# A change to a kernel

A Trainium2 kernel in raw Bass. Each change is traced through the code before it is run; then its result is given, and at the end why.

## The inputs

From the reference program:

~~~python
kernel_name = 'mk_flamingo_gated_d2_seqx_r8_682f0c'
~~~

The reference program's inputs, by name, type and shape:

~~~text
x: float32 [8, 128, 256]
ctx_2048: float32 [8, 128, 256]
g_xattn: float32 [2]
g_ffn: float32 [2]
L0_ffn_base_W: float32 [256, 256]
L0_ffn_router_W: float32 [32, 256]
L0_ffn_A: float32 [64, 256]
L0_ffn_B: float32 [256, 64]
L0_ffn_biases: float32 [64]
L1_xattn_ssm_kernel: float32 [16, 256]
L1_xattn_D: float32 [16]
L1_ffn_W1: float32 [8, 256, 512]
L1_ffn_b1: float32 [8, 512]
L1_ffn_W2: float32 [8, 512, 512]
L1_ffn_b2: float32 [8, 512]
L1_ffn_W3: float32 [8, 512, 256]
L1_ffn_b3: float32 [8, 256]
L1_ffn_Wg: float32 [256, 8]
L1_ffn_bg: float32 [8]
~~~

## The kernel

This version passes the check below. Parts that the changes do not touch are left out, as marked.

~~~python
from contextlib import ExitStack
import concourse.bass as bass
from concourse import mybir
F32 = mybir.dt.float32
F32R = mybir.dt.float32r
BF16 = mybir.dt.bfloat16
I32 = mybir.dt.int32
U32 = mybir.dt.uint32
ALU = mybir.AluOpType
ACT = mybir.ActivationFunctionType
AX = mybir.AxisListType
P = 128
EPS = 1e-5
MASKED = -1e30
TAKEN = -3e38
def flamingo_two_layers(nc, x, ctx_2048, ctx_t, ctx_t_rev, g_xattn, g_ffn, lora_w, lora_bt, lora_biases,
                        ssm_kernel, ssm_d, w1, w2, w3, b1, b2, b3, wg, bg, head_halves, out):
    NB, S, DM = x.shape
    assert S == P and DM == 2 * P
    NH, HD = 16, DM // 16
    G = 4
    NG = NH // G
    NR = lora_biases.shape[0]
    NRT = NR // 2
    TOP = 8
    CH = ssm_d.shape[0]
    CD = P // CH
    L = DM
    NE, _, HF = w1.shape
    KF = HF // P
    NT = (2 * NB * S - NE) // P + NE
    SCALING = 2
    OH = 32
    sorted_x = nc.dram_tensor("sorted_x", [NT * P, DM], F32, kind="Internal").ap()
    sorted_y = nc.dram_tensor("sorted_y", [NT * P, DM], F32, kind="Internal").ap()
    kernels = nc.dram_tensor("kernels", [CH, P - 1 + L], F32, kind="Internal").ap()
    with ExitStack() as ctx:
        def sb(name, shape, dt=F32):
            return ctx.enter_context(nc.sbuf_tensor(name, shape, dt))
        def sem(name):
            return ctx.enter_context(nc.semaphore(name))
        X = sb("X", [P, NB, DM])
        HN = sb("HN", [P, NB, DM])
# ... lines 44 to 50 left out
        anti = sb("anti", [P, P])
        causal = sb("causal", [P, G, P], BF16)
        before = sb("before", [P, P], BF16)
        ones = sb("ones", [P, P], BF16)
        halves = sb("halves", [P, 2])
        gates = sb("gates", [P, 4])
# ... lines 57 to 104 left out
        HT = sb("HT", [P, NB, 2, P])
        with ExitStack() as room:
            def sa(name, shape, dt=F32):
                return room.enter_context(nc.sbuf_tensor(name, shape, dt))
            C = sa("C", [P, NB, DM])
# ... lines 110 to 121 left out
        with ExitStack() as room:
            def sl(name, shape, dt=F32):
                return room.enter_context(nc.sbuf_tensor(name, shape, dt))
            LW = sl("LW", [P, 2, NRT + NR + DM])
            LB = sl("LB", [NR, DM])
# ... lines 127 to 135 left out
        with ExitStack() as room:
            def sc_(name, shape, dt=F32):
                return room.enter_context(nc.sbuf_tensor(name, shape, dt))
            kp = sc_("kp", [CH, P - 1 + L])
            dcol = sc_("dcol", [CH, 1])
            CT = sc_("CT", [P, 2, NB, P])
            QT = sc_("QT", [P, 2, NB, P])
            us = [sc_(f"us{p}", [P, L]) for p in range(2)]
            kv = [sc_(f"kv{p}", [P, 2, NB, CD * CD]) for p in range(2)]
            z = [sc_(f"z{p}", [P, NB, CD * CD]) for p in range(4)]
            YO = sc_("YO", [P, 2, NB, P])
        xg = [sb(f"xg{p}", [P, DM]) for p in range(2)]
        xh = [sb(f"xh{p}", [P, 2, P], F32R) for p in range(2)]
        xl = [sb(f"xl{p}", [P, 2, P], F32R) for p in range(2)]
        a1 = [sb(f"a1{p}", [P, HF]) for p in range(2)]
        a2 = [sb(f"a2{p}", [P, HF]) for p in range(2)]
        h1h = sb("h1h", [P, KF, P], F32R)
        h1l = sb("h1l", [P, KF, P], F32R)
        h2h = sb("h2h", [P, KF, P], F32R)
        h2l = sb("h2l", [P, KF, P], F32R)
        yt = [sb(f"yt{p}", [P, DM]) for p in range(2)]
        gy = [sb(f"gy{p}", [P, 2, DM]) for p in range(2)]
        bank = [ctx.enter_context(nc.psum_tensor(f"bank{i}", [P, 512], F32)) for i in range(8)]
        loaded_x = sem("loaded_x")
        loaded_c = sem("loaded_c")
        loaded_ct = [sem("loaded_ct0"), sem("loaded_ct1")]
        loaded_small = sem("loaded_small")
        loaded_lora = sem("loaded_lora")
        loaded_ctx_rev = sem("loaded_ctx_rev")
        loaded_bias = sem("loaded_bias")
        loaded_b2 = sem("loaded_b2")
        loaded_u = [sem("loaded_u0"), sem("loaded_u1")]
        loaded_w = [sem("loaded_w1"), sem("loaded_w2"), sem("loaded_w3")]
        cleared = sem("cleared")
        consts = sem("consts")
        pool_step = sem("pool_step")
        dve_step = sem("dve_step")
        tanh_done = sem("tanh_done")
        var_done = sem("var_done")
        rstd_done = sem("rstd_done")
        xn_done = sem("xn_done")
        q_turned = sem("q_turned")
        qh_done = sem("qh_done")
        va_done = sem("va_done")
        scores_done = sem("scores_done")
        max_done = sem("max_done")
        shifted = sem("shifted")
        out_step = sem("out_step")
        probs_done = sem("probs_done")
        p_turned = sem("p_turned")
        pt_done = sem("pt_done")
        pv_done = sem("pv_done")
        os_done = sem("os_done")
        o_turned = sem("o_turned")
        attn_done = sem("attn_done")
        stats_done = sem("stats_done")
        normed = sem("normed")
        h_turned = sem("h_turned")
        ht_done = sem("ht_done")
        routed = sem("routed")
        sig_done = sem("sig_done")
        gated = sem("gated")
        g_turned = sem("g_turned")
        mgt_done = sem("mgt_done")
        ffn_done = sem("ffn_done")
        x2_done = sem("x2_done")
        kv_done = sem("kv_done")
        conv_done = sem("conv_done")
        z_done = sem("z_done")
        yo_done = sem("yo_done")
        y_turned = sem("y_turned")
        x3_done = sem("x3_done")
        logits_done = sem("logits_done")
        gexp_done = sem("gexp_done")
        gshift_done = sem("gshift_done")
        chosen_done = sem("chosen_done")
        counted = sem("counted")
        slots_done = sem("slots_done")
        plan_done = sem("plan_done")
        scattered = sem("scattered")
        loaded_xg = [sem("loaded_xg0"), sem("loaded_xg1")]
        x_turned = sem("x_turned")
        xh_done = sem("xh_done")
        xl_done = sem("xl_done")
        l1_done = sem("l1_done")
        l2_done = sem("l2_done")
        l3_done = sem("l3_done")
        a1_done = sem("a1_done")
        a2_done = sem("a2_done")
        g1_done = sem("g1_done")
        g2_done = sem("g2_done")
        h1_turned = sem("h1_turned")
        h2_turned = sem("h2_turned")
        h1h_done = sem("h1h_done")
        h1l_done = sem("h1l_done")
        h2h_done = sem("h2h_done")
        h2l_done = sem("h2l_done")
        y_done = sem("y_done")
        stored_y = [sem("stored_y0"), sem("stored_y1")]
        kernel_row = sem("kernel_row")
        kernels_stored = sem("kernels_stored")
        split_w = [sem("split_w1"), sem("split_w2"), sem("split_w3")]
        gathered = [sem("gathered0"), sem("gathered1")]
        final_done = sem("final_done")
        stored_out = [sem("stored_out0"), sem("stored_out1")]
        CREDIT = 8
        by_dve = (xn_done, shifted, attn_done, z_done, a1_done, a2_done, xl_done, h1l_done, h2l_done, y_done, final_done)
        by_act = (os_done, qh_done, probs_done, pt_done, g1_done, g2_done, xh_done, h1h_done, h2h_done)
        by_pe = (o_turned, q_turned, scores_done, p_turned, pv_done, conv_done, l1_done, l2_done, l3_done, x_turned,
                 h1_turned, h2_turned)
        by_pool = (va_done, kv_done)
        ringed = {s.name for s in by_dve + by_act + by_pe + by_pool}
        def of(s, n):
            assert s.name in ringed
            return n + CREDIT
        def give_credit(eng, sems):
            for s in sems:
                eng.sem_inc(s, CREDIT)
        GROUPS = NB * NG
        def run_groups(eng, step):
            for t in range(-NG, NG):
                step(t, t % (2 * NG), t // NG)
            with eng.Fori(0, (NB - 2) // 2) as i:
                for q in range(NG, 3 * NG):
                    step(i * 2 * NG + q, q % (2 * NG), i * 2 + q // NG)
            for t in range(GROUPS - NG, GROUPS + NG + 1):
                step(t, t % (2 * NG), t // NG)
        def within(t, n):
            return not isinstance(t, int) or 0 <= t < n
        FULL = 1
        PAIRS = (NT - 4) // 2
        def run_steps(eng, step):
            for t in range(-4, FULL):
                step(t, t % 2, t // 2)
            with eng.Fori(0, PAIRS) as i:
                for q in range(FULL, FULL + 2):
                    step(i * 2 + q, q % 2, i + q // 2)
            for t in range(FULL + 2 * PAIRS, NT + 1):
                step(t, t % 2, t // 2)
        def exists(t):
            return not isinstance(t, int) or 0 <= t < NT
        block = ctx.enter_context(nc.Block())
        def to_all(ap, n):
            return bass.AP(ap.tensor, ap.offset, [[0, P], [1, n]])
        N_SMALL = 7
        N_CLEAR = -(-NT * DM // 2048)
        @block.sync
        def _(sp):
            sp.dma_start(X[:, :, :], x.rearrange("b p d -> p b d")).then_inc(loaded_x, 16)
            sp.dma_start(halves[:, :], head_halves).then_inc(loaded_small, 16)
            sp.dma_start(gates[:, 0:2], to_all(g_xattn, 2)).then_inc(loaded_small, 16)
            sp.dma_start(gates[:, 2:4], to_all(g_ffn, 2)).then_inc(loaded_small, 16)
            sp.dma_start(C[:, :, :], ctx_2048.rearrange("b p d -> p b d")).then_inc(loaded_c, 16)
            sp.dma_start(lbias[:, :], to_all(lora_biases, NR)).then_inc(loaded_small, 16)
            sp.dma_start(bgb[:, :], to_all(bg, NE)).then_inc(loaded_small, 16)
            sp.dma_start(wg_sb[:, :, :], wg.rearrange("(c p) n -> p c n", p=P)).then_inc(loaded_small, 16)
            sp.dma_start(LB[:, :], lora_bt).then_inc(loaded_small, 16)
            with sp.Fori(0, NB // 2) as i:
                for p in range(2):
                    sp.wait_ge(scores_done, of(scores_done, i * 2 * NG + (p * NG - NG)))
                    src = ctx_t[bass.ds(2 * i + p, 1), :, :].rearrange("o (c p) s -> p (o c) s", p=P)
                    sp.dma_start(ct[p][:, :, :], src).then_inc(loaded_ct[p], 16)
            sp.dma_start(LW[:, :, :], lora_w.rearrange("(c p) n -> p c n", p=P)).then_inc(loaded_lora, 16)
            for b in range(NB):
                sp.dma_start(CT[:, :, b, :], ctx_t_rev[b].rearrange("(c p) s -> p c s", p=P)).then_inc(loaded_ctx_rev, 16)
            sp.wait_ge(consts, 1)
            sp.dma_start(kp[:, P - 1:P - 1 + L], ssm_kernel).then_inc(kernel_row, 16)
            sp.dma_start(dcol[:, :], ssm_d.rearrange("(h o) -> h o", o=1)).then_inc(kernel_row, 16)
            rows = sorted_x.rearrange("(t p) d -> p t d", p=P)
            for t in range(0, NT, 2048 // DM):
                n = min(2048 // DM, NT - t)
                sp.dma_start(rows[:, t:t + n, :], zeros[:, 0:n * DM].rearrange("p (t d) -> p t d", d=DM)).then_inc(cleared, 16)
            sp.dma_start(B1[:, :], to_all(b1, NE * HF)).then_inc(loaded_bias, 16)
            sp.dma_start(B3[:, :], to_all(b3, NE * DM)).then_inc(loaded_bias, 16)
            sp.wait_ge(kernel_row, 33)
            sp.dma_start(kernels, kp[:, :]).then_inc(kernels_stored, 16)
            sp.wait_ge(kernels_stored, 16)
            with sp.Fori(0, CH // 2) as i:
                for p in range(2):
                    sp.wait_ge(conv_done, of(conv_done, i * 4 + (2 * p - 2)))
                    src = bass.AP(kernels.tensor, (2 * i + p) * (P - 1 + L), [[1, P], [1, L]])
                    sp.dma_start(us[p][:, :], src).then_inc(loaded_u[p], 16)
            sp.wait_ge(scattered, 16 * 2 * NB)
            def step(t, par, half):
                if exists(t + 4):
                    sp.wait_ge(x_turned, of(x_turned, t + 3))
                    sp.dma_start(xg[par][:, :], sorted_x[bass.ts(t + 4, P), :]).then_inc(loaded_xg[par], 16)
                if exists(t - 1):
                    sp.wait_ge(y_done, of(y_done, t))
                    sp.dma_start(sorted_y[bass.ts(t - 1, P), :], yt[1 - par][:, :]).then_inc(stored_y[1 - par], 16)
            run_steps(sp, step)
            for b in range(NB):
                sp.wait_ge(final_done, of(final_done, b + 1))
                sp.dma_start(out[b], X[:, b, :]).then_inc(stored_out[b % 2], 16)
            for p in range(2):
                sp.wait_ge(stored_out[p], 16 * NB // 2)
        @block.gpsimd
        def _(pool):
            give_credit(pool, by_pool)
            n_after = [0]
            def after(ins):
                n_after[0] += 1
                ins.then_inc(pool_step, 1)
                pool.wait_ge(pool_step, n_after[0])
            pool.memset(kp[:, :], 0.0)
            pool.memset(zeros[:, :], 0.0).then_inc(consts, 1)
            pool.memset(minus_half[:, :], -0.5)
            pool.memset(onesr[:, :], 1.0)
            pool.memset(ident[:, :], 0.0)
            pool.memset(identb[:, :], 0.0)
            pool.memset(causal[:, :, :], 0.0)
            pool.memset(ones[:, :], 1.0)
            for p in range(2):
                pool.memset(va[p][:, :, HD:OH], 0.0)
            after(pool.memset(before[:, :], 1.0))
            for p in range(2):
                pool.memset(va[p][:, :, HD:HD + 1], 1.0)
            pool.affine_select(out=ident[:, :], in_=ident[:, :], compare_op=ALU.not_equal, fill=1.0, base=0,
                               pattern=[[-1, P]], channel_multiplier=1)
            pool.affine_select(out=identb[:, :], in_=identb[:, :], compare_op=ALU.not_equal, fill=1.0, base=0,
                               pattern=[[-1, P]], channel_multiplier=1)
            pool.affine_select(out=causal[:, :, :], in_=causal[:, :, :], compare_op=ALU.is_ge, fill=MASKED, base=0,
                               pattern=[[0, G], [-1, P]], channel_multiplier=1)
            pool.affine_select(out=before[:, :], in_=before[:, :], compare_op=ALU.is_gt, fill=0.0, base=0,
                               pattern=[[1, P]], channel_multiplier=-1)
            pool.iota(iota8[:, :], pattern=[[1, NE]], base=0, channel_multiplier=0)
            pool.iota(iota_rows[:, :], pattern=[[P, NE]], base=0, channel_multiplier=0)
            pool.iota(iotat[:, :], pattern=[[1, 32]], base=-3, channel_multiplier=0).then_inc(consts, 1)
            for raw, w, loaded in ((raw1, w1, loaded_w[0]), (raw2, w2, loaded_w[1]), (raw3, w3, loaded_w[2])):
                pool.dma_start(raw[:, :, :], w[0].rearrange("(c p) n -> p c n", p=P)).then_inc(loaded, 16)
            norms = [0]
            def inverse_deviation():
                for half in range(2):
                    norms[0] += 1
                    tiles = slice(half * NB // 2, (half + 1) * NB // 2)
                    pool.wait_ge(var_done, norms[0])
                    pool.tensor_tensor(rstd[:, tiles], ve[:, tiles], minus_half[:, tiles], ALU.pow).then_inc(rstd_done, 1)
            inverse_deviation()
            parts = ((raw1, s1h, s1l, loaded_w[0], split_w[0]), (raw2, s2h, s2l, loaded_w[1], split_w[1]),
                     (raw3, s3h, s3l, loaded_w[2], split_w[2]))
            def split(e, k):
                raw, high, low, loaded, done = parts[k]
                pool.wait_ge(loaded, (e + 1) * 16)
                pool.tensor_scalar(high[:, e % 2, :, :], raw[:, :, :], 1.0, 1.0, ALU.mult, ALU.mult).then_inc(done, 1)
                pool.wait_ge(done, 2 * e + 1)
                pool.tensor_tensor(low[:, e % 2, :, :], raw[:, :, :], high[:, e % 2, :, :].bitcast(F32),
                                   ALU.subtract).then_inc(done, 1)
                if e + 1 < NE:
                    pool.wait_ge(done, 2 * e + 2)
                    pool.dma_start(raw[:, :, :], (w1, w2, w3)[k][e + 1].rearrange("(c p) n -> p c n", p=P)).then_inc(loaded, 16)
            def values(i, p):
                pool.wait_ge(pv_done, of(pv_done, i * 2 * NG + (p * NG - NG)))
                pool.wait_ge(loaded_c, 16)
                src = C[:, bass.ds(2 * i + p, 1), :].rearrange("p o (h d) -> p (o h) d", d=HD)
                pool.tensor_copy(va[p][:, :, 0:HD], src).then_inc(va_done, 1)
            for p in range(2):
                values(0, p)
            for e in range(2):
                split(e, 0)
                split(e, 2)
            with pool.Fori(1, NB // 2) as i:
                for p in range(2):
                    values(i, p)
            pool.wait_ge(kernel_row, 32)
            pool.tensor_tensor(kp[:, P - 1:P], kp[:, P - 1:P], dcol[:, :], ALU.add).then_inc(kernel_row, 1)
            inverse_deviation()
            def products(i, p):
                pool.wait_ge(conv_done, of(conv_done, i * 4 + (2 * p - 2)))
                for c in range(2):
                    kk = CT[:, c, :, bass.ds((2 * i + p) * CD, CD)]
                    o = kv[p][:, c, :, :].rearrange("p b (i j) -> p b i j", j=CD)
                    shape = [P, NB, CD, CD]
                    pool.tensor_tensor(o, kk.unsqueeze(3).broadcast_to(shape), kk.unsqueeze(2).broadcast_to(shape),
                                       ALU.mult).then_inc(kv_done, 1)
            split(0, 1)
            pool.wait_ge(loaded_ctx_rev, 16 * NB)
            for p in range(2):
                products(0, p)
            split(1, 1)
            inverse_deviation()
            with pool.Fori(1, CH // 2) as i:
                for p in range(2):
                    products(i, p)
            inverse_deviation()
            pool.wait_ge(cleared, 16 * N_CLEAR)
            pool.wait_ge(slots_done, 1)
            for b in range(NB):
                for k in range(2):
                    pool.indirect_dma_start(out=sorted_x, out_offset=bass.IndirectOffsetOnAxis(ap=slot2[:, k, b:b + 1], axis=0),
                                            in_=HN[:, b, :], in_offset=None).then_inc(scattered, 16)
            pool.wait_ge(plan_done, 1)
            for e in range(2, NE):
                last = pool.value_load(tiles_to_i[0:1, e - 2:e - 1], min_val=1, max_val=NT)
                for k, passed in enumerate((l1_done, l2_done, l3_done)):
                    pool.wait_ge(passed, of(passed, last))
                    pool.tensor_tensor(pace[:, :], onesr[:, 0:1], onesr[:, 0:1], ALU.mult)
                    split(e, k)
            for p in range(2):
                pool.wait_ge(stored_y[p], 16 * ((NT + 1 - p) // 2))
            for b in range(NB):
                pool.wait_ge(final_done, of(final_done, b - 1))
                for k in range(2):
                    pool.indirect_dma_start(out=gy[b % 2][:, k, :], out_offset=None, in_=sorted_y,
                                            in_offset=bass.IndirectOffsetOnAxis(ap=slot2[:, k, b:b + 1], axis=0)
                                            ).then_inc(gathered[b % 2], 16)
        @block.tensor
        def _(pe):
            give_credit(pe, by_pe)
            TQ, TO, SB, PTB, OB = bank[0], bank[1], bank[2:4], bank[4:6], bank[6:8]
            pe.wait_ge(consts, 2)
            def step(t, n, b):
                p, r = n // NG, n % NG
                if r == 1 and within(b + 1, NB):
                    pe.wait_ge(xn_done, of(xn_done, b + 2))
                    pe.wait_ge(qh_done, of(qh_done, b * 2 + 2))
                    for c in range(2):
                        last = pe.transpose(TQ[:, c * P:(c + 1) * P], xn[1 - p][:, c * P:(c + 1) * P], ident[:, :])
                    last.then_inc(q_turned, 1)
                if within(t, GROUPS):
                    if r == 0:
                        pe.wait_ge(loaded_ct[p], 16 * (b // 2 + 1) if isinstance(b, int) else b * 8 + (16 - 8 * p))
                        pe.wait_ge(qh_done, of(qh_done, b * 2 + 2))
                    pe.wait_ge(shifted, of(shifted, t - 1))
                    o = SB[n % 2]
                    pe.matmul(o[:, :], identb[:, :], causal[:, :, :].rearrange("p g k -> p (g k)"), start=True, stop=False,
                              skip_group_check=True)
                    for j in range(G):
                        c, odd = j // 2, j % 2
                        last = pe.matmul(o[:, j * P:(j + 1) * P], qh[p][odd][32 * r:32 * r + 32, c, :],
                                         ct[p][32 * r:32 * r + 32, c, :], start=False, stop=(j == G - 1), skip_group_check=True)
                    last.then_inc(scores_done, 1)
                if within(t - 2, GROUPS):
                    pe.wait_ge(probs_done, of(probs_done, t - 1))
                    pe.wait_ge(pt_done, of(pt_done, t - 3))
                    for j in range(G):
                        last = pe.transpose(PTB[n % 2][:, j * P:(j + 1) * P], pr[n % 2][:, j, :], ident[:, :])
                    last.then_inc(p_turned, 1)
                if within(t - 3, GROUPS):
                    m = (n - 3) % (2 * NG)
                    pm, rm = m // NG, m % NG
                    if rm == 0:
                        pe.wait_ge(va_done, of(va_done, b + 1))
                        pe.wait_ge(os_done, of(os_done, b - 1))
                    pe.wait_ge(pt_done, of(pt_done, t - 2))
                    for j in range(G):
                        h = 8 * (j // 2) + 2 * rm + j % 2
                        last = pe.matmul(OB[pm][32 * j:32 * j + 32, rm * P:(rm + 1) * P], va[pm][:, h, :], pt[m % 2][:, j, :],
                                         start=True, stop=True, skip_group_check=True)
                    last.then_inc(pv_done, 1)
                if r == 3 and within(b - 1, NB):
                    pe.wait_ge(os_done, of(os_done, b))
                    pe.wait_ge(attn_done, of(attn_done, b - 1))
                    for k in range(NG):
                        last = pe.transpose(TO[:, k * P:(k + 1) * P], os_[:, k, :], ident[:, :])
                    last.then_inc(o_turned, 1)
            run_groups(pe, step)
            pairs = [0]
            def turn_norm(banks):
                first = 2 * pairs[0]
                for b in range(NB):
                    pe.wait_ge(normed, first + b + 1)
                    if b >= 4 and b % 2 == 0:
                        pe.wait_ge(ht_done, pairs[0] - 1)
                    for c in range(2):
                        last = pe.transpose(banks[(b // 2) % 2][:, (2 * (b % 2) + c) * P:(2 * (b % 2) + c + 1) * P],
                                            HN[:, b, c * P:(c + 1) * P], ident[:, :])
                    if b % 2:
                        pairs[0] += 1
                        last.then_inc(h_turned, 1)
            turn_norm(bank[0:2])
            pe.wait_ge(loaded_lora, 16)
            pe.wait_ge(loaded_small, 16 * N_SMALL)
            pe.wait_ge(attn_done, of(attn_done, NB))
            NW = NRT + NR
            for b in range(NB):
                if b % 2 == 0:
                    pe.wait_ge(ht_done, b // 2 + 1)
                for c in range(2):
                    last = pe.matmul(bank[2 + b // 4][:, (b % 4) * P:(b % 4) * P + NW], HT[:, b, c, :], LW[:, c, 0:NW],
                                     start=(c == 0), stop=(c == 1), skip_group_check=True)
                if b % 4 == 3:
                    last.then_inc(routed, 1)
            for b in range(NB):
                o = bank[4 + b // 2][:, (b % 2) * DM:(b % 2 + 1) * DM]
                for c in range(2):
                    pe.matmul(o, HT[:, b, c, :], LW[:, c, NW:NW + DM], start=(b % 2 == 0 and c == 0), stop=False,
                              skip_group_check=True)
            for b in range(NB):
                pe.wait_ge(gated, b + 1)
# ... lines 525 to 527 left out
            for b in range(NB):
                o = bank[4 + b // 2][:, (b % 2) * DM:(b % 2 + 1) * DM]
                if b % 4 == 0:
                    pe.wait_ge(mgt_done, b // 4 + 1)
                last = pe.matmul(o, mgT[:, b, :], LB[:, :], start=False, stop=True, skip_group_check=True)
                if b % 2:
                    last.then_inc(ffn_done, 1)
            YB = bank[2:6]
            def convolve(i, p):
                pe.wait_ge(loaded_u[p], i * 16 + 16)
                for c in range(2):
# ... lines 539 to 543 left out
                    if c == 0:
                        last = pe.matmul(o, us[p][:, 0:P], rhs[:, 0, :], start=True, stop=True)
                    else:
                        pe.matmul(o, us[p][:, P:2 * P], rhs[:, 0, :], start=True, stop=False)
                        last = pe.matmul(o, us[p][:, 0:P], rhs[:, 1, :], start=False, stop=True)
                    last.then_inc(conv_done, 1)
            convolve(0, 0)
            pe.wait_ge(x2_done, NB // 2)
            convolve(0, 1)
            turn_norm(bank[0:2])
            with pe.Fori(1, CH // 2) as i:
                for p in range(2):
                    convolve(i, p)
            pe.wait_ge(yo_done, 1)
            for b in range(NB):
                if b >= 4:
                    pe.wait_ge(x3_done, b - 3)
                for c in range(2):
                    last = pe.transpose(bank[b % 4][:, c * P:(c + 1) * P], YO[:, c, b, :], ident[:, :])
                last.then_inc(y_turned, 1)
            turn_norm(bank[4:6])
            for b in range(NB):
                if b % 2 == 0:
                    pe.wait_ge(ht_done, 8 + b // 2 + 1)
                for c in range(2):
                    last = pe.matmul(bank[6][:, b * NE:(b + 1) * NE], HT[:, b, c, :], wg_sb[:, c, :],
                                     start=(c == 0), stop=(c == 1), skip_group_check=True)
            last.then_inc(logits_done, 1)
            pe.wait_ge(chosen_done, 1)
            pe.matmul(bank[7][:, 0:NB * NE], before[:, :], chosen[:, :, :].rearrange("p b e -> p (b e)"), start=True,
                      stop=False, skip_group_check=True)
            for b in range(NB - 1):
                for b2 in range(b + 1, NB):
                    pe.matmul(bank[7][:, b2 * NE:(b2 + 1) * NE], ones[:, :], chosen[:, b, :],
                              start=False, stop=(b == NB - 2), skip_group_check=True)
            for b in range(NB):
                last = pe.matmul(bank[4][:, 0:NE], ones[:, :], chosen[:, b, :], start=(b == 0), stop=(b == NB - 1))
            last.then_inc(counted, 1)
            pe.wait_ge(plan_done, 1)
            def experts(t):
                v = pe.value_load(step_e[0:1, bass.ds(t + 2, 1)], min_val=0, max_val=NE ** 3 - 1)
                return {-1: v % NE, 1: (v // NE) % NE, 2: v // (NE * NE)}
            def layer(e, k, o, high, low, w_high, w_low, n_k, done):
                pe.wait_ge(split_w[k], e * 2 + 2)
                for j in range(n_k):
                    for m, (a, w) in enumerate(((high, w_high), (high, w_low), (low, w_high))):
                        last = pe.matmul(o, a[:, j, :], w[:, bass.ds(e % 2, 1), j, :].rearrange("p o n -> p (o n)"),
                                         start=(j == 0 and m == 0), stop=(j == n_k - 1 and m == 2))
                last.then_inc(done, 1)
            def turn(o, src, n_k, done):
                for j in range(n_k):
                    last = pe.transpose(o[:, j * P:(j + 1) * P], src[:, j * P:(j + 1) * P], ident[:, :])
                last.then_inc(done, 1)
            def step(t, par, half):
                e = experts(t) if not isinstance(t, int) or t >= -2 else {}
                if exists(t - 1):
                    pe.wait_ge(h2h_done, of(h2h_done, t))
                    pe.wait_ge(h2l_done, of(h2l_done, t))
                    pe.wait_ge(y_done, of(y_done, t - 1))
                    layer(e[-1], 2, bank[5][:, 0:DM], h2h, h2l, s3h, s3l, KF, l3_done)
                if exists(t + 1):
                    pe.wait_ge(g1_done, of(g1_done, t + 2))
                    pe.wait_ge(h1l_done, of(h1l_done, t + 1))
                    turn(bank[1], a1[1 - par], KF, h1_turned)
                if exists(t):
                    pe.wait_ge(g2_done, of(g2_done, t + 1))
                    pe.wait_ge(h2l_done, of(h2l_done, t))
                    turn(bank[2], a2[par], KF, h2_turned)
                if exists(t + 2):
                    pe.wait_ge(xh_done, of(xh_done, t + 3))
                    pe.wait_ge(xl_done, of(xl_done, t + 3))
                    pe.wait_ge(a1_done, of(a1_done, t + 2))
                    layer(e[2], 0, bank[3][:, :], xh[par], xl[par], s1h, s1l, 2, l1_done)
                if exists(t + 3):
                    pe.wait_ge(loaded_xg[1 - par], 16 * (half + (par + 3) // 2 + 1))
                    pe.wait_ge(xl_done, of(xl_done, t + 3))
                    turn(bank[0], xg[1 - par], 2, x_turned)
                if exists(t + 1):
                    pe.wait_ge(h1h_done, of(h1h_done, t + 2))
                    pe.wait_ge(h1l_done, of(h1l_done, t + 2))
                    pe.wait_ge(a2_done, of(a2_done, t + 1))
                    layer(e[1], 1, bank[4][:, :], h1h, h1l, s2h, s2l, KF, l2_done)
            run_steps(pe, step)
        @block.scalar
        def _(act):
            give_credit(act, by_act)
            act.wait_ge(loaded_small, 16 * N_SMALL)
            act.activation(tg[:, :], gates[:, :], ACT.Tanh).then_inc(tanh_done, 1)
            def step(t, n, b):
                p, r = n // NG, n % NG
                if within(t, GROUPS):
                    act.wait_ge(shifted, of(shifted, t + 1))
                    act.activation(pr[n % 2][:, :, :], pr[n % 2][:, :, :], ACT.Exp).then_inc(probs_done, 1)
                if r == 1 and within(b + 1, NB):
                    act.wait_ge(q_turned, of(q_turned, b + 2))
                    act.wait_ge(scores_done, of(scores_done, b * NG))
                    for odd in range(2):
                        act.activation(qh[1 - p][odd][:, :, :], bank[0][:, 0:DM].rearrange("p (c s) -> p c s", c=2), ACT.Copy,
                                       scale=halves[:, odd:odd + 1]).then_inc(qh_done, 1)
                if within(t - 2, GROUPS):
                    act.wait_ge(p_turned, of(p_turned, t - 1))
                    act.wait_ge(pv_done, of(pv_done, t - 3))
                    act.activation(pt[n % 2][:, :, :], bank[4 + n % 2][:, :].rearrange("p (g s) -> p g s", g=G),
                                   ACT.Copy).then_inc(pt_done, 1)
                if r == 2 and within(b - 1, NB):
                    act.wait_ge(pv_done, of(pv_done, b * NG))
                    act.wait_ge(o_turned, of(o_turned, b - 1))
                    act.activation(os_[:, :, :], bank[6 + (1 - p)][:, :].rearrange("p (r s) -> p r s", r=NG),
                                   ACT.Copy).then_inc(os_done, 1)
            run_groups(act, step)
            copied = [0]
            def copy_turned(banks, dst):
                for k in range(NB // 2):
                    copied[0] += 1
                    act.wait_ge(h_turned, copied[0])
                    act.activation(dst(k), banks[k % 2][:, :].rearrange("p (b c s) -> p b c s", b=2, c=2),
                                   ACT.Copy).then_inc(ht_done, 1)
            copy_turned(bank[0:2], lambda k: HT[:, 2 * k:2 * k + 2, :, :])
            for k in range(2):
                act.wait_ge(routed, k + 1)
                act.activation(sg[:, 4 * k:4 * k + 4, :], bank[2 + k][:, :].rearrange("p (b n) -> p b n", b=4)[:, :, 0:NRT],
                               ACT.Exp, scale=-1.0).then_inc(sig_done, 1)
            for k in range(2):
                act.wait_ge(g_turned, k + 1)
                act.activation(mgT[:, 4 * k:4 * k + 4, :], bank[k][0:NR, :].rearrange("p (b s) -> p b s", b=4),
                               ACT.Copy).then_inc(mgt_done, 1)
            copy_turned(bank[0:2], lambda k: QT[:, :, 2 * k:2 * k + 2, :].rearrange("p c b s -> p b c s"))
            act.wait_ge(x2_done, NB)
            act.dma_start(B2[:, :], to_all(b2, NE * HF)).then_inc(loaded_b2, 16)
            copy_turned(bank[4:6], lambda k: HT[:, 2 * k:2 * k + 2, :, :])
            act.wait_ge(gshift_done, 1)
            act.activation(gl[:, :, :], gl[:, :, :], ACT.Exp).then_inc(gexp_done, 1)
            act.activation(gelu_table[:, :], ones[:, 0:1], ACT.Gelu)
            def step(t, par, half):
                if exists(t):
                    act.wait_ge(a2_done, of(a2_done, t + 1))
                    act.activation(a2[par][:, :], a2[par][:, :], ACT.Gelu).then_inc(g2_done, 1)
                if exists(t + 1):
                    act.wait_ge(h1_turned, of(h1_turned, t + 2))
                    act.wait_ge(l2_done, of(l2_done, t + 1))
                    act.activation(h1h[:, :, :], bank[1][:, :].rearrange("p (k s) -> p k s", k=KF), ACT.Copy).then_inc(h1h_done, 1)
                if exists(t):
                    act.wait_ge(h2_turned, of(h2_turned, t + 1))
                    act.wait_ge(l3_done, of(l3_done, t))
                    act.activation(h2h[:, :, :], bank[2][:, :].rearrange("p (k s) -> p k s", k=KF), ACT.Copy).then_inc(h2h_done, 1)
                if exists(t + 2):
                    act.wait_ge(a1_done, of(a1_done, t + 3))
                    act.activation(a1[par][:, :], a1[par][:, :], ACT.Gelu).then_inc(g1_done, 1)
                if exists(t + 3):
                    act.wait_ge(x_turned, of(x_turned, t + 4))
                    act.wait_ge(l1_done, of(l1_done, t + 2))
                    act.activation(xh[1 - par][:, :, :], bank[0][:, 0:DM].rearrange("p (c s) -> p c s", c=2),
                                   ACT.Copy).then_inc(xh_done, 1)
            run_steps(act, step)
        @block.vector
        def _(dve):
            give_credit(dve, by_dve)
            n_after = [0]
            def after(ins):
                n_after[0] += 1
                ins.then_inc(dve_step, 1)
                dve.wait_ge(dve_step, n_after[0])
            norms = [0]
            halves_of_batches = [range(0, NB // 2), range(NB // 2, NB)]
            def add_up(batches):
                for b in batches:
                    ins = dve.bn_aggr(mv[:, b, :], stats[:, b, :])
                after(ins)
                some = slice(batches[0], batches[-1] + 1)
                dve.tensor_scalar(ve[:, some], mv[:, some, 1], EPS, None, ALU.add).then_inc(var_done, 1)
            def norm(batches):
                norms[0] += 1
                dve.wait_ge(rstd_done, norms[0])
                for b in batches:
                    dve.tensor_scalar(HN[:, b, :], X[:, b, :], mv[:, b, 0:1], rstd[:, b:b + 1], ALU.subtract,
                                      ALU.mult).then_inc(normed, 1)
            def update_and_norm(update, updated):
                for batches in halves_of_batches:
                    for b in batches:
                        update(b)
                    dve.wait_ge(updated, batches[-1] + 1)
                    for b in batches:
                        ins = dve.bn_stats(stats[:, b, :], X[:, b, :])
                    after(ins)
                    add_up(batches)
                for batches in halves_of_batches:
                    norm(batches)
# ... lines 731 to 738 left out
            def step(t, n, b):
                p, r = n // NG, n % NG
                if r == 0 and within(b + 1, NB):
                    dve.wait_ge(q_turned, of(q_turned, b))
                    nb = b + 1
                    dve.tensor_scalar(xn[1 - p][:, :], X[:, bass.ds(nb, 1), :].rearrange("p o d -> p (o d)"),
                                      mv[:, bass.ds(nb, 1), 0:1].rearrange("p o d -> p (o d)"), rstd[:, bass.ds(nb, 1)],
                                      ALU.subtract, ALU.mult).then_inc(xn_done, 1)
                if within(t, GROUPS):
                    dve.wait_ge(scores_done, of(scores_done, t + 1))
                    sg_ = bank[2 + n % 2][:, :].rearrange("p (g k) -> p g k", g=G)
                    dve.tensor_reduce(mx[:, n % 2, :], sg_, AX.X, ALU.max).then_inc(max_done, 1)
                    dve.wait_ge(max_done, t + 1)
                    dve.wait_ge(p_turned, of(p_turned, t - 1))
                    dve.tensor_tensor(pr[n % 2][:, :, :], sg_, mx[:, n % 2, :].unsqueeze(2).broadcast_to([P, G, P]),
                                      ALU.subtract).then_inc(shifted, 1)
                if r == 3 and within(b - 1, NB):
                    def then(k, ins):
                        ins.then_inc(out_step, 1)
                        dve.wait_ge(out_step, (b - 1) * 4 + k)
                    dve.wait_ge(o_turned, of(o_turned, b))
                    o = bank[1][:, :].rearrange("p (r g d) -> p r g d", r=NG, g=G)
                    w = rsum[:, :].rearrange("p (r g) -> p r g", g=G)
                    then(1, dve.reciprocal(w, o[:, :, :, HD]))
                    then(2, dve.tensor_scalar(rsum[:, :], rsum[:, :], tg[:, 0:1], None, ALU.mult))
                    for c in range(2):
                        ins = dve.tensor_tensor(on[:, c * P:(c + 1) * P].rearrange("p (r o d) -> p r o d", o=2, d=HD),
                                                o[:, :, 2 * c:2 * c + 2, 0:HD],
                                                w[:, :, 2 * c:2 * c + 2].unsqueeze(3).broadcast_to([P, NG, 2, HD]), ALU.mult)
                        if c == 0:
                            ins.then_inc(out_step, 1)
                    then(4, ins)
                    xb = X[:, bass.ds(b - 1, 1), :].rearrange("p o d -> p (o d)")
                    dve.tensor_tensor(xb, on[:, :], xb, ALU.add).then_inc(attn_done, 1)
                    dve.wait_ge(attn_done, of(attn_done, b))
                    dve.bn_stats(stats[:, bass.ds(b - 1, 1), :].rearrange("p o d -> p (o d)"), xb).then_inc(stats_done, 1)
# ... lines 775 to 781 left out
            for k, batches in enumerate(halves_of_batches):
                some = slice(batches[0], batches[-1] + 1)
                dve.wait_ge(sig_done, k + 1)
                after(dve.tensor_scalar(sg[:, some, :], sg[:, some, :], 1.0, None, ALU.add))
                ins = dve.reciprocal(sg[:, some, :], sg[:, some, :])
            after(ins)
# ... lines 788 to 797 left out
            after(dve.reciprocal(r8[:, :], s8[:, :]))
            dve.tensor_scalar(r8[:, :], r8[:, :], float(TOP * SCALING), None, ALU.mult)
            after(dve.scalar_tensor_tensor(out=rep[:, :, :], in0=rep[:, :, :], scalar=TAKEN, in1=sc[:, :, :],
                                           op0=ALU.is_equal, op1=ALU.mult))
# ... lines 802 to 805 left out
            def add_ffn(b):
                if b % 2 == 0:
                    dve.wait_ge(ffn_done, b // 2 + 1)
                dve.scalar_tensor_tensor(out=X[:, b, :], in0=bank[4 + b // 2][:, (b % 2) * DM:(b % 2 + 1) * DM],
                                         scalar=tg[:, 2:3], in1=X[:, b, :], op0=ALU.mult, op1=ALU.add).then_inc(x2_done, 1)
# ... lines 811 to 815 left out
            def weigh(i, n):
                p, c = n // 2, n % 2
                cols = bass.ds((2 * i + p) * CD, CD)
                dve.wait_ge(conv_done, of(conv_done, i * 4 + (n + 1)))
                dve.wait_ge(dve_step, i * 4 + (first_sum + n - 3))
                dve.tensor_tensor(z_ij[n], bank[2 + n][:, :].rearrange("p (b i j) -> p b i j", b=NB, j=CD),
                                  QT[:, c, :, cols].unsqueeze(3).broadcast_to(by_ij), ALU.mult).then_inc(z_done, 1)
            def sum_up(i, n):
                p, c = n // 2, n % 2
                cols = bass.ds((2 * i + p) * CD, CD)
                dve.wait_ge(z_done, of(z_done, i * 4 + (n + 1)))
                dve.tensor_reduce(YO[:, c, :, cols], z_ij[n].rearrange("p b i j -> p b j i"), AX.X, ALU.add).then_inc(dve_step, 1)
# ... lines 828 to 842 left out
            def add_hyena(b):
                dve.wait_ge(y_turned, b + 1)
                dve.scalar_tensor_tensor(out=X[:, b, :], in0=bank[b % 4][:, 0:DM], scalar=tg[:, 1:2], in1=X[:, b, :],
                                         op0=ALU.mult, op1=ALU.add).then_inc(x3_done, 1)
# ... lines 847 to 859 left out
            after(ins)
            dve.tensor_scalar(wtok[:, :, :], top8[:, :, 0:2], tg[:, 3:4], None, ALU.mult)
            for b in range(NB):
                ins = dve.max_index(tidx[:, b, :], top8[:, b, :], gl[:, b, :])
# ... lines 864 to 874 left out
            after(dve.tensor_reduce(tiles_of[:, :], over[:, :, :], AX.X, ALU.add))
            after(dve.tensor_scalar(tiles_of[:, :], tiles_of[:, :], 1.0, None, ALU.max))
            after(dve.tensor_tensor_scan(tiles_to[:, :], onesr[:, :], tiles_of[:, :], 0.0, ALU.mult, ALU.add))
            after(dve.tensor_tensor(first_slot[:, :], tiles_to[:, :], tiles_of[:, :], ALU.subtract))
            after(dve.tensor_scalar(first_slot[:, :], first_slot[:, :], float(P), None, ALU.mult))
            after(dve.tensor_tensor(slotf[:, :, :], bank[7][:, 0:NB * NE].rearrange("p (b e) -> p b e", e=NE),
                                    first_slot[:, :].unsqueeze(1).broadcast_to(by_e), ALU.add))
# ... lines 882 to 900 left out
            def bias_at(t, table, n):
                e = dve.value_load(et[0:1, bass.ds(t + 3, 1)], min_val=0, max_val=NE - 1)
                return table[:, bass.ds(e * n, n)]
            def low(dst, src, high_part, done):
                dve.tensor_tensor(dst, src, high_part.bitcast(F32), ALU.subtract).then_inc(done, 1)
            def step(t, par, half):
                if exists(t):
                    bias = bias_at(t, B2, HF)
                    dve.wait_ge(l2_done, of(l2_done, t + 1))
                    dve.wait_ge(h2_turned, of(h2_turned, t - 1))
                    dve.tensor_tensor(a2[par][:, :], bank[4][:, :], bias, ALU.add).then_inc(a2_done, 1)
                if exists(t - 1):
                    bias = bias_at(t - 1, B3, DM)
                    dve.wait_ge(l3_done, of(l3_done, t))
                    dve.wait_ge(stored_y[1 - par], 16 * (half + (par - 1) // 2))
                    dve.tensor_tensor(yt[1 - par][:, :], bank[5][:, 0:DM], bias, ALU.add).then_inc(y_done, 1)
                if exists(t + 1):
                    dve.wait_ge(h1h_done, of(h1h_done, t + 2))
                    dve.wait_ge(l2_done, of(l2_done, t + 1))
                    low(h1l[:, :, :], bank[1][:, :].rearrange("p (k s) -> p k s", k=KF), h1h[:, :, :], h1l_done)
                if exists(t):
                    dve.wait_ge(h2h_done, of(h2h_done, t + 1))
                    dve.wait_ge(l3_done, of(l3_done, t))
                    low(h2l[:, :, :], bank[2][:, :].rearrange("p (k s) -> p k s", k=KF), h2h[:, :, :], h2l_done)
                if exists(t + 2):
                    bias = bias_at(t + 2, B1, HF)
                    dve.wait_ge(l1_done, of(l1_done, t + 3))
                    dve.wait_ge(h1_turned, of(h1_turned, t + 1))
                    dve.tensor_tensor(a1[par][:, :], bank[3][:, :], bias, ALU.add).then_inc(a1_done, 1)
                if exists(t + 3):
                    dve.wait_ge(xh_done, of(xh_done, t + 4))
                    dve.wait_ge(l1_done, of(l1_done, t + 2))
                    low(xl[1 - par][:, :, :], bank[0][:, 0:DM].rearrange("p (c s) -> p c s", c=2), xh[1 - par][:, :, :], xl_done)
# ... lines 934 to 940 left out
def kernel(**inputs):
# ... lines 942 to 975 left out
    for name, v in arrays.items():
        v = np.ascontiguousarray(v)
        feed[f"in_{name}"] = v
        args[name] = nc.dram_tensor(f"in_{name}", v.shape, mybir.dt.from_np(v.dtype), kind="ExternalInput").ap()
    result = nc.dram_tensor("result", a["x"].shape, mybir.dt.float32, kind="ExternalOutput").ap()
# ... lines 981 to 984 left out
~~~

## The check

Each version is built for the chip and then run in the instruction-level simulator with its race detector on. The run must end, and the outputs must be finite and agree with the reference within bounds. A version can fail by a data race, a semaphore race, a deadlock, NaN or inf, wrong values, a read of memory that it has not written, or a refusal by the build. The simulator fills memory that was never written with NaN and refuses most reads of bytes that still belong to an earlier tile.

## Change 1, to the kernel above

~~~diff
--- before.py
+++ after.py
@@ -443,6 +443,10 @@
             give_credit(pe, by_pe)
             TQ, TO, SB, PTB, OB = bank[0], bank[1], bank[2:4], bank[4:6], bank[6:8]
             pe.wait_ge(consts, 2)
+            def warm_up(n, o):
+                for _ in range(n):
+                    pe.matmul(o[:, :], ones[:, :], causal[:, :, :].rearrange("p g k -> p (g k)"), start=True, stop=True)
+            warm_up(13, TO)
             def step(t, n, b):
                 p, r = n // NG, n % NG
                 if r == 1 and within(b + 1, NB):
@@ -623,6 +627,8 @@
                     pe.wait_ge(h1l_done, of(h1l_done, t + 2))
                     pe.wait_ge(a2_done, of(a2_done, t + 1))
                     layer(e[1], 1, bank[4][:, :], h1h, h1l, s2h, s2l, KF, l2_done)
+            pe.wait_ge(scattered, 16 * (2 * NB - 6))
+            warm_up(20, bank[5])
             run_steps(pe, step)
         @block.scalar
         def _(act):
~~~

### Trace

1. Hunks.
 - Hunk 1: adds helper `warm_up(n, o)` on the tensor queue and calls `warm_up(13, TO)` after `pe.wait_ge(consts, 2)`. It reads `ones` [128,128] BF16 and `causal` [128,512] BF16, and writes all of `bank[1]`.
 - Hunk 2: before `run_steps(pe, step)` adds `pe.wait_ge(scattered, 16 * (2 * NB - 6))`, then 20 matmuls into `bank[5]`.

2. Are the operands written before the first call? The gpsimd queue runs `pool.memset(ones[:, :], 1.0)`, then `after(pool.memset(before...))`, then `affine_select` on `causal`, then the iota with `.then_inc(consts, 1)`. The first consts increment is on `zeros`, the second on that last iota. Each Q7 core takes its share in order and completion needs all eight cores, so consts 2 follows both writes. Neither operand is rewritten in the printed lines, and both come from `sb`, so no `room` scope ends their lifetime. Closed by `pe.wait_ge(consts, 2)`.

3. Are the matmuls legal? K=128, M=128, N=512, both operands BF16, output FP32: 512 * 4 = 2048 bytes, one bank. Each has start and stop set, so nothing accumulates between them. The masked entries are -1e30; a column sums at most 127 of them, -1.27e32, finite in FP32. `causal` is already used as a moving operand and `ones` as a stationary one. Legal.

4. Does `bank[1]` collide with another engine? Its first printed vector read follows `dve.wait_ge(o_turned, of(o_turned, b))`, whose increment comes from the transposes into TO. Those follow the warm-up on the tensor queue, where matmuls complete in program order. With `r == 3 and within(b - 1, NB)`, the first is in batch 1, and it overwrites all four 128-column parts. The CREDIT of 8 is added inside `of`, so the credit alone does not satisfy the first read (b=1 waits for 9). Lines 731 to 738 are left out; no verdict rests on them.

5. Does `bank[5]` collide? Its last earlier users:
 - convolution banks 2 to 5, read by `weigh`;
 - `turn_norm(bank[4:6])`, read by `copy_turned(bank[4:6], ...)` on scalar.
 NB is 8, as `ht_done` counts four per turn. The logits loop waits `ht_done` at 8 + b // 2 + 1: 9, 10, 11, 12. Value 12 means the last scalar copy out of bank 5 has completed. `counted` uses bank 4, the prefix counts bank 7. The next bank 5 writer is `layer(e[-1], 2, bank[5]...)`, on the same queue; vector reads it after `l3_done`. Closed by `pe.wait_ge(ht_done, 8 + b // 2 + 1)`.

6. Can the new wait hang? The scatters need `cleared` and `slots_done`. The count they follow comes from `last.then_inc(counted, 1)`, which precedes the wait on the tensor queue, and `plan_done` is already awaited there. Pool issues all 16 scatters before its expert loop that waits on l1_done. Total 16 * 16 = 256, and 160 is reached. No cycle.

7. Which increments meet 160? The loop issues, for b=0..7 and k=0..1, an `indirect_dma_start(...).then_inc(scattered, 16)` with no wait between issues. The first trip can bring 16, the tenth 160, the last 256. Issue order does not give completion order: the Trainium skill's DMA page says nothing orders DMAs across the 16 engines and that two DMAs in flight sharing a semaphore can let a wait below the total pass on a later one's early completions. So 160 may consist of ten whole scatters or parts of up to sixteen.

8. Does another line order those increments? Sync's `sp.wait_ge(scattered, 16 * 2 * NB)` needs all 256, so only one set of increments meets it. The comparable shared counters are also awaited at their totals: `loaded_small` at 16 * 7, `loaded_ctx_rev` at 16 * NB, `cleared` at 16 * N_CLEAR. For `loaded_ct`, the next load is issued after `scores_done`, which follows the consumer's wait. For 160 out of 256 no printed line puts the last six DMAs behind the wait.

9. Does the early pass damage data? The 20 matmuls read only `ones` and `causal`, and the expert steps take rows through `loaded_xg`, issued after sync's full wait. Values stay right; the fault is in the semaphore alone.

10. Weighing: both warm-ups are clean in operands, banks and flags, and no deadlock appears. The one unordered item is the partial wait on `scattered`, present on every schedule since all 16 scatters may be in flight. The forecast is a semaphore race at that wait; the remaining doubt is whether the detector takes one gpsimd queue's DMA completions as ordered.

Verdict before the run: it fails with a semaphore race (chance of passing: 29 in 100).

### Result

The version failed with a semaphore race.

~~~text
SemaphoreRace: PE (I-1432) waits for semaphore $160 scattered >= 160, which can be met by Pool (I-420) (incremented it to 16), Pool (I-423) (incremented it to 32), Pool (I-426) (incremented it to 48), Pool (I-429) (incremented it to 64), Pool (I-432) (incremented it to 80), Pool (I-435) (incremented it to 96), Pool (I-438) (incremented it to 112), Pool (I-441) (incremented it to 128), Pool (I-444) (incremented it to 144), Pool (I-447) (incremented it to 160) and also by Pool (I-438) (incremented it to 112), Pool (I-441) (incremented it to 128), Pool (I-444) (incremented it to 144), Pool (I-447) (incremented it to 160), Pool (I-450) (incremented it to 176), Pool (I-453) (incremented it to 192), Pool (I-456) (incremented it to 208), Pool (I-459) (incremented it to 224), Pool (I-462) (incremented it to 240), Pool (I-465) (incremented it to 256): on hardware the wait may pass after either.
~~~

## Trying a fix

Step 7 found it: PE's wait for `scattered` >= 160 lists I-438 to I-465, ending at 256, as a second way to 160. A repair must exclude the last six scatters from that count; a separate semaphore does so and keeps the early warm-up.

~~~diff
--- before.py
+++ after.py
@@ -214,4 +214,5 @@
         plan_done = sem("plan_done")
         scattered = sem("scattered")
+        scattered_last = sem("scattered_last")
         loaded_xg = [sem("loaded_xg0"), sem("loaded_xg1")]
         x_turned = sem("x_turned")
@@ -316,5 +317,6 @@
                     src = bass.AP(kernels.tensor, (2 * i + p) * (P - 1 + L), [[1, P], [1, L]])
                     sp.dma_start(us[p][:, :], src).then_inc(loaded_u[p], 16)
-            sp.wait_ge(scattered, 16 * 2 * NB)
+            sp.wait_ge(scattered, 16 * (2 * NB - 6))
+            sp.wait_ge(scattered_last, 16 * 6)
             def step(t, par, half):
                 if exists(t + 4):
@@ -423,5 +425,5 @@
                 for k in range(2):
                     pool.indirect_dma_start(out=sorted_x, out_offset=bass.IndirectOffsetOnAxis(ap=slot2[:, k, b:b + 1], axis=0),
-                                            in_=HN[:, b, :], in_offset=None).then_inc(scattered, 16)
+                                            in_=HN[:, b, :], in_offset=None).then_inc(scattered if b < NB - 3 else scattered_last, 16)
             pool.wait_ge(plan_done, 1)
             for e in range(2, NE):
~~~

Batches 0 to 4 issue ten scatters, so `scattered` ends at 160, the count PE awaits. Batches 5 to 7 raise `scattered_last` to 96. Sync awaits both totals before it loads rows. The new risks are one more semaphore and a left-out line that likely does not, but could, wait for `scattered` at 256. A bank fault hidden behind the semaphore race is possible, but steps 4 and 5 make it unlikely. Chance of passing: 92 in 100.

The patched version passed the check.

The run confirms that each wait now meets a semaphore's total, 160 or 96, on the simulator; the patched version was not run on a chip. The patch cures the fault, keeps both warm-ups and the early wait, and gives up nothing printed. "A repair must exclude the last six scatters from that count" is false: PE waiting for all 256 would also close the race. The run ended, so no left-out line waits for `scattered` above 160.

## Why change 1 failed

The rule, which the Trainium skill's DMA page states, is that issue order does not order DMA completions, so a wait below the total of DMAs in flight on one semaphore does not say which have landed. Before the change the only printed wait was sync's `sp.wait_ge(scattered, 16 * 2 * NB)`, which needs every increment.

On a chip the wait could pass early, as the skill states. The printed code shows no data harmed: the warm-up reads `ones` and `causal`, and the `sorted_x` loads into `xg` still follow sync's full wait. A chip run of this is not run.

The trace in hindsight. Steps 7 and 8 decided it. Step 4 leaves lines 731 to 738 open. The patched version keeps both warm-ups, so the check raised nothing against their operands or banks. The doubt in step 10 is settled for this wait: the checker does not treat the `scattered` increments of the DMAs in flight on one gpsimd queue as ordered. Step 9's finding that values stay right remains a reading of the code, not run on the failing version.

To carry over. When a change adds a wait below the total on a semaphore that several DMAs in flight increment, check whether other increments than the intended ones can meet it; a group that must be awaited early needs its own semaphore, unless the other DMAs are ordered after that wait or after the group's own increments.
